# Selective-scan state-space block followed by a gated feed-forward network

A Trainium2 kernel in raw Bass, and a series of changes to it. Each change is traced through the code, then its result is given.

The first block walks 16 tiles of 512 tokens, alternating two batch rows, and each tile has 16 steps: four groups of four states times four channel groups. In each step the scalar engine writes `decay`, GpSimd writes `drive`, the vector engine scans them into `h`, and the tensor engine sums the states into `ysum` through an identity matmul. The projections, convolution and gates of the next tile and the output projection and normalisation of the previous tile are interleaved into the same steps. Counting semaphores such as `scanned`, `decay_done`, `drive_done` and `h_summed` order every reuse of a slot, while the sync queue broadcasts the B rows through DRAM and moves the token tiles. A second block then runs the gated feed-forward layers over the stored result.

## The inputs

The reference program's inputs, by name, type and shape:

~~~text
L0_attn_x: float32 [2, 4096, 256]
L0_attn_W_in: float32 [256, 1024]
L0_attn_b_in: float32 [1024]
L0_attn_conv_w: float32 [512, 1, 4]
L0_attn_conv_b: float32 [512]
L0_attn_W_x: float32 [512, 32]
L0_attn_b_x: float32 [32]
L0_attn_W_dt: float32 [512, 512]
L0_attn_b_dt: float32 [512]
L0_attn_A_log: float32 [512, 16]
L0_attn_D: float32 [512]
L0_attn_W_out: float32 [512, 256]
L0_attn_b_out: float32 [256]
L0_ffn_w1_w: float32 [1024, 256]
L0_ffn_w1_s: float32 [1024]
L0_ffn_w2_w: float32 [1024, 256]
L0_ffn_w2_s: float32 [1024]
L0_ffn_h1_w: float32 [1024, 1024]
L0_ffn_h1_s: float32 [1024]
L0_ffn_h2_w: float32 [1024, 1024]
L0_ffn_h2_s: float32 [1024]
L0_ffn_w3_w: float32 [256, 1024]
L0_ffn_w3_s: float32 [256]
~~~

## The kernel

This version passes the check below. Parts that the changes do not touch are left out, as marked.

~~~python
from contextlib import ExitStack
import concourse.bass as bass
from concourse import mybir
F32 = mybir.dt.float32
F32R = mybir.dt.float32r
ALU = mybir.AluOpType
ACT = mybir.ActivationFunctionType
P = 128
T = 512
TB = T // P
LN_EPS = 1e-5
EXP_LN = "natural_log_exp_and_others"
def mamba_block(nc, w, x, x1, b_scratch):
    NBATCH, SEQ, DM = x.shape
    DI, NS = w["A_log"].shape
    NTAP = w["conv_w"].shape[2]
    G = DI // P
    KM = DM // P
    Q = 4
    NQ = NS // Q
    STEPS = NQ * G
    S = SEQ // T
    NPROJ = 2 * G
    NFRONT = KM + NPROJ + 1 + G
    FB = 3
    DVE_HALVES = (1, 2, 4, 5, 6, 8, 11, 13)
    H_SLOTS = 3
    H_SLOT = [i % H_SLOTS for i in range(STEPS - 1)] + [1]
    H_BEFORE = [max(j for j in range(-STEPS, i) if H_SLOT[j] == H_SLOT[i]) for i in range(STEPS)]
    PROJ_STEPS = (1, 2, 5, 6)
    TAP_STEP = 3
    CONV_STEP = 4
    SILU_STEP = 8
    B_STEP = 9
    DT_STEP = 11
    Y_GROUPS = 2
    OUT_STEPS = (3, 4)
    RES_STEPS = (4, 5)
    NORM_STEP = 7
    ROOT_STEP = 8
    SCALE_STEP = 9
    X_STEP = 10
    assert NBATCH == 2 and NFRONT % FB == 0 and STEPS == 16 and NPROJ == 2 * len(PROJ_STEPS)
    ctx = ExitStack()
    with ctx:
        def sb(name, shape, dt=F32):
            return ctx.enter_context(nc.sbuf_tensor(name, shape, dt))
        def sem(name):
            return ctx.enter_context(nc.semaphore(name))
# ... lines 50 to 67 left out
        u = sb("u", [P, 2, G, T])
        zs = sb("zs", [P, 2, G, T])
        dt_raw = sb("dt_raw", [P, T])
        dt_exp = sb("dt_exp", [P, T])
        dt_ln = sb("dt_ln", [P, T])
        dt_tmp = sb("dt_tmp", [P, T])
        delta = sb("delta", [P, 2, G, T])
        du = sb("du", [P, 2, G, T])
        b_rows = xT[0:NS, 0, :]
        b_all = sb("b_all", [P, NS, T])
        decay = sb("decay", [P, 2, Q, T])
        drive = sb("drive", [P, 2, Q, T])
        h = sb("h", [P, H_SLOTS, Q, T])
        state = sb("state", [P, 2, G, NS])
        r = sb("r", [P, TB, DM])
        stats = sb("stats", [P, TB, 6])
        mv = sb("mv", [P, TB, 2])
        rs = sb("rs", [P, 4, TB])
        ysum = [ctx.enter_context(nc.psum_tensor(f"ysum{g}", [P, T], F32)) for g in range(G)]
        front = [ctx.enter_context(nc.psum_tensor(f"front{i}", [P, T], F32)) for i in range(FB)]
        attn = ctx.enter_context(nc.psum_tensor("attn", [P, 2, DM], F32))
# ... lines 89 to 93 left out
        x_loaded = [sem(f"x_loaded{b}") for b in range(2)]
        front_full = sem("front_full")
        front_evac = sem("front_evac")
        first_tap = sem("first_tap")
        conv_done = sem("conv_done")
        carried = sem("carried")
        gates = sem("gates")
        act_chain = sem("act_chain")
        dve_chain = sem("dve_chain")
        delta_done = sem("delta_done")
        du_done = sem("du_done")
        b_stored = sem("b_stored")
        b_loaded = [sem(f"b_loaded{q}") for q in range(NQ)]
        decay_done = sem("decay_done")
        drive_done = sem("drive_done")
        scanned = sem("scanned")
        saved = sem("saved")
        h_summed = sem("h_summed")
        halved = sem("halved")
        y_done = sem("y_done")
        y_evac = sem("y_evac")
        attn_full = sem("attn_full")
        x_used = sem("x_used")
        residual = sem("residual")
        rs_ln = sem("rs_ln")
# ... lines 119 to 123 left out
        SOFT = 4
# ... lines 125 to 139 left out
        WEIGHTS = 16 * len(weight_loads)
        def for_tiles(eng, body):
            for b in range(2):
                body(0, b)
            with eng.Fori(1, S - 1) as s:
                for b in range(2):
                    body(s, b)
            for b in range(2):
                body(S - 1, b)
        def is_first(s, b):
            return isinstance(s, int) and s == 0 and b == 0
        def is_last(s, b):
            return isinstance(s, int) and s == S - 1 and b == 1
        def wait(eng, semaphore, value):
            if not (isinstance(value, int) and value <= 0):
                eng.wait_ge(semaphore, value)
        @block.sync
        def _(sp):
            for dst, src in weight_loads:
                sp.dma_start(dst, src, allow_slow_non_contiguous=True).then_inc(weights_in, 16)
            def load_x(s, b):
                sp.dma_start(x_tok[:, b], x[b, bass.ds(s * T, T), :].rearrange("(c p) d -> p c d", p=P)
                             ).then_inc(x_loaded[b], 16)
            def move_b(n, between=lambda: None):
                for q in range(NQ):
                    wait(sp, b_loaded[q], 16 * n)
                wait(sp, front_evac, NFRONT * n + KM + NPROJ + 1)
                sp.dma_start(b_scratch, b_rows).then_inc(b_stored, 16)
                wait(sp, b_stored, 16 * n + 16)
                sp.sem_inc(sp_passed, 1)
                for q in range(NQ):
                    if q == NQ - 1:
                        between()
                    wait(sp, drive_done, 2 * (STEPS * (n - 1) + (q + 1) * G))
                    sp.dma_start(b_all[:, q * Q:(q + 1) * Q, :],
                                 b_scratch[q * Q:(q + 1) * Q, :].rearrange("(o n) t -> o n t", o=1)
                                 .broadcast_to([P, Q, T])).then_inc(b_loaded[q], 16)
            def store_x1(s, b, n):
                wait(sp, x1_ready, TB * n + TB)
                sp.sem_inc(sp_passed, 1)
                sp.dma_start(x1[b, bass.ds(s * T, T), :].rearrange("(c p) d -> p c d", p=P), r[:]
                             ).then_inc(x1_stored, 16)
            load_x(0, 0)
            load_x(0, 1)
            move_b(0)
            def tile(s, b):
                n = 2 * s + b
                if not is_first(s, b):
                    store_x1(s if b == 1 else s - 1, 1 - b, n - 1)
                if is_last(s, b):
                    return
                def next_x():
                    if not (isinstance(s, int) and s == S - 1):
                        wait(sp, x_used, n + 1)
                        sp.sem_inc(sp_passed, 1)
                        load_x(s + 1, b)
                move_b(n + 1, next_x)
            for_tiles(sp, tile)
            store_x1(S - 1, 1, 2 * S - 1)
            sp.wait_ge(x1_stored, 16 * 2 * S)
        @block.gpsimd
        def _(pool):
            nc.gpsimd.memset(ident[:], 0.0).then_inc(ident_zero, 1)
# ... lines 203 to 205 left out
            def tile(s, b):
                n = 2 * s + b
                for q in range(NQ):
                    pool.wait_ge(b_loaded[q], 16 * n + 16)
                    for g in range(G):
                        i = q * G + g
                        if q == 0:
                            pool.wait_ge(du_done, G * n + g + 1)
                        for k in range(0, Q, 2):
                            wait(pool, scanned, Q * (STEPS * n + i - 2) + k + 2)
                            nc.gpsimd.tensor_tensor(
                                drive[:, i % 2, k:k + 2], b_all[:, q * Q + k:q * Q + k + 2, :],
                                du[:, b, g:g + 1, :].broadcast_to([P, 2, T]), ALU.mult
                            ).then_inc(drive_done, 1)
            for_tiles(pool, tile)
        @block.scalar
        def _(act):
            act.wait_ge(weights_in, WEIGHTS)
            act.preload_act_table_set(EXP_LN)
            nc.scalar.activation(a_neg[:], a_log[:], ACT.Exp).then_inc(a_exp, 1)
            def evacuate(n, i, dst, bias=None):
                act.wait_ge(front_full, NFRONT * n + i + 1)
                rows = dst.shape[0]
                if bias is None:
                    nc.scalar.copy(dst, front[i % FB][:rows, :]).then_inc(front_evac, 1)
                else:
                    nc.scalar.activation(dst, front[i % FB][:rows, :], ACT.Identity, bias=bias
                                         ).then_inc(front_evac, 1)
            def front_part(n, b, i, half):
                if i == 0:
                    wait(act, b_stored, 16 * n)
                    evacuate(n, half, xT[:, half, :])
                elif i in PROJ_STEPS:
                    first = 2 * PROJ_STEPS.index(i)
                    if first == G:
                        wait(act, attn_full, 2 * (n - 1))
                    j = first + half
                    if j < G:
                        if j == 0:
                            wait(act, conv_done, G * n)
                        evacuate(n, KM + j, xh_pad[:, j, NTAP - 1:], b_in[:, j:j + 1])
                    else:
                        evacuate(n, KM + j, zs[:, b, j - G, :], b_in[:, j:j + 1])
                elif i in (TAP_STEP, TAP_STEP + 1):
                    g = 2 * (i - TAP_STEP) + half
                    act.wait_ge(front_evac, NFRONT * n + KM + g + 1)
                    act.wait_ge(carried, 2 * n + 2)
                    wait(act, y_done, G * (n - 1))
                    nc.scalar.activation(u[:, b, g, :], xh_pad[:, g, 0:T], ACT.Identity,
                                         bias=conv_b[:, g:g + 1], scale=conv_w[:, g, 0:1]
                                         ).then_inc(first_tap, 1)
                elif i == SILU_STEP and half == 1:
                    act.wait_ge(front_evac, NFRONT * n + KM + NPROJ)
                    nc.scalar.activation(zs[:, b], zs[:, b], ACT.Silu).then_inc(gates, 1)
                    act.wait_ge(conv_done, G * n + G)
                    nc.scalar.activation(u[:, b], u[:, b], ACT.Silu).then_inc(gates, 1)
                    act.preload_act_table_set(EXP_LN)
                elif i == B_STEP and half == 1:
                    evacuate(n, KM + NPROJ, b_rows, b_b[:])
                elif DT_STEP <= i < DT_STEP + G and half == 1:
                    g = i - DT_STEP
                    wait(act, delta_done, G * n + g)
                    evacuate(n, KM + NPROJ + 1 + g, dt_raw[:], b_dt[:, g:g + 1])
                    act.wait_ge(front_evac, NFRONT * n + KM + NPROJ + 2 + g)
                    link = SOFT * (G * n + g)
                    nc.scalar.activation(dt_ln[:], dt_raw[:], ACT.Abs).then_inc(act_chain, 1)
                    act.wait_ge(act_chain, link + 1)
                    nc.scalar.activation(dt_exp[:], dt_ln[:], ACT.Exp, scale=-1.0).then_inc(act_chain, 1)
                    act.wait_ge(act_chain, link + 2)
                    nc.scalar.activation(dt_tmp[:], dt_exp[:], ACT.Identity, bias=1.0).then_inc(act_chain, 1)
                    nc.scalar.activation(dt_ln[:], dt_exp[:], ACT.Ln, bias=1.0).then_inc(act_chain, 1)
# ... lines 277 to 279 left out
            def tail_part(n, i):
                if i == ROOT_STEP:
                    act.wait_ge(var_ready, n + 1)
                    nc.scalar.activation(rs[:, 1], rs[:, 0], ACT.Ln).then_inc(rs_ln, 1)
                    act.wait_ge(rs_ln, 2 * n + 1)
                    nc.scalar.activation(rs[:, 2], rs[:, 1], ACT.Exp, scale=-0.5).then_inc(rs_ln, 1)
            def tile(s, b):
                n = 2 * s + b
                for q in range(NQ):
                    for g in range(G):
                        i = q * G + g
                        if q == 0:
                            act.wait_ge(delta_done, G * n + g + 1)
                        wait(act, scanned, Q * (STEPS * n + i - 1))
                        if is_first(s, b) and i == 0:
                            act.wait_ge(a_ready, 1)
                        for k in range(Q):
                            st = q * Q + k
                            nc.scalar.activation(decay[:, i % 2, k], delta[:, b, g, :], ACT.Exp,
                                                 scale=a_neg[:, g, st:st + 1]).then_inc(decay_done, 1)
                            if k % 2 == 1 and i >= 1 and not is_last(s, b):
                                front_part(n + 1, 1 - b, i - 1, k // 2)
                        if not is_first(s, b):
                            tail_part(n - 1, i)
                if not is_last(s, b):
                    for half in range(2):
                        front_part(n + 1, 1 - b, STEPS - 1, half)
            for_tiles(act, tile)
            tail_part(2 * S - 1, ROOT_STEP)
        @block.tensor
        def _(pe):
            def free_bank(n, i):
                wait(pe, front_evac, NFRONT * n + i - FB + 1)
            def front_part(n, b, i, s_next):
                if i == 0:
                    pe.wait_ge(x_loaded[b], 16 * s_next + 16)
                    for k in range(KM):
                        free_bank(n, k)
                        for c in range(TB):
                            mm = nc.tensor.transpose(front[k % FB][:, c * P:(c + 1) * P],
                                                     x_tok[:, b, c, k * P:(k + 1) * P], ident[:])
                        mm.then_inc(front_full, 1)
                elif i in PROJ_STEPS:
                    if i == 1:
                        pe.wait_ge(front_evac, NFRONT * n + KM)
                    first = 2 * PROJ_STEPS.index(i)
                    for j in range(first, first + 2):
                        free_bank(n, KM + j)
                        for k in range(KM):
                            mm = nc.tensor.matmul(front[(KM + j) % FB][:], w_in[:, k, j * P:(j + 1) * P],
                                                  xT[:, k, :], start=(k == 0), stop=(k == KM - 1))
                        mm.then_inc(front_full, 1)
                elif i == B_STEP:
                    pe.wait_ge(gates, 2 * n + 2)
                    m = KM + NPROJ
                    free_bank(n, m)
                    for k in range(G):
                        mm = nc.tensor.matmul(front[m % FB][:NS, :], w_b[:, k, :], u[:, b, k, :],
                                              start=(k == 0), stop=(k == G - 1))
                    mm.then_inc(front_full, 1)
                elif DT_STEP <= i < DT_STEP + G:
                    g = i - DT_STEP
                    m = KM + NPROJ + 1 + g
                    free_bank(n, m)
                    for k in range(G):
                        mm = nc.tensor.matmul(front[m % FB][:], w_dt[:, k, g * P:(g + 1) * P], u[:, b, k, :],
                                              start=(k == 0), stop=(k == G - 1))
                    mm.then_inc(front_full, 1)
            def tail_part(n, b, i):
                if i in OUT_STEPS:
                    half = OUT_STEPS.index(i)
                    pe.wait_ge(y_done, G * n + G)
                    wait(pe, residual, 2 * n + half)
                    for c in range(2):
                        tb = 2 * half + c
                        for k in range(G):
                            mm = nc.tensor.matmul(attn[:, c, :], zs[:, b, k, tb * P:(tb + 1) * P], w_out[:, k, :],
                                                  start=(k == 0), stop=(k == G - 1))
                    mm.then_inc(attn_full, 1)
            pe.wait_ge(weights_in, WEIGHTS)
            pe.wait_ge(ident_ready, 1)
            for i in range(STEPS):
                front_part(0, 0, i, 0)
            def tile(s, b):
                n = 2 * s + b
                for q in range(NQ):
                    for g in range(G):
                        i = q * G + g
                        if not is_last(s, b):
                            front_part(n + 1, 1 - b, i, s + b)
                        if i in DVE_HALVES:
                            pe.wait_ge(halved, len(DVE_HALVES) * n + DVE_HALVES.index(i) + 1)
                            states = [h[:, H_SLOT[i], k, :] for k in range(Q // 2)]
                        else:
                            pe.wait_ge(scanned, Q * (STEPS * n + i + 1))
                            states = [h[:, H_SLOT[i], k, :] for k in range(Q)]
                        if q == 0:
                            wait(pe, y_evac, G * (n - 1) + g + 1)
                        for k, hk in enumerate(states):
                            mm = nc.tensor.matmul(ysum[g][:], ident[:], hk, start=(q == 0 and k == 0),
                                                  stop=(q == NQ - 1 and k == len(states) - 1))
                        mm.then_inc(h_summed, 1)
                        if not is_first(s, b):
                            tail_part(n - 1, 1 - b, i)
            for_tiles(pe, tile)
# ... lines 385 to 387 left out
        def _(dve):
            dve.wait_ge(weights_in, WEIGHTS)
            dve.wait_ge(a_exp, 1)
            nc.vector.memset(state[:], 0.0).then_inc(saved, 1)
            nc.vector.memset(carry[:], 0.0).then_inc(carried, 1)
            nc.vector.tensor_scalar(a_neg[:], a_neg[:], -1.0, None, ALU.mult).then_inc(a_ready, 1)
            def front_part(n, b, i, chain):
                if i == 0:
                    dve.wait_ge(carried, 2 * n + 1)
                    wait(dve, conv_done, G * n)
                    nc.vector.tensor_copy(xh_pad[:, :, 0:NTAP - 1], carry[:, b]).then_inc(carried, 1)
                if CONV_STEP <= i < CONV_STEP + G:
                    g = i - CONV_STEP
                    dve.wait_ge(first_tap, G * n + g + 1)
                    for t in range(1, NTAP):
                        if t > 1:
                            chain[0] += 1
                            dve.wait_ge(dve_chain, chain[0])
                        last = nc.vector.scalar_tensor_tensor(
                            u[:, b, g, :], xh_pad[:, g, t:t + T], conv_w[:, g, t:t + 1], u[:, b, g, :],
                            ALU.mult, ALU.add)
                        last.then_inc(conv_done if t == NTAP - 1 else dve_chain, 1)
                    if g == G - 1:
                        nc.vector.tensor_copy(carry[:, b], xh_pad[:, :, T:T + NTAP - 1]).then_inc(carried, 1)
                if DT_STEP + 1 <= i < DT_STEP + 1 + G:
                    g = i - DT_STEP - 1
                    dve.wait_ge(act_chain, SOFT * (G * n + g) + SOFT)
                    nc.vector.scalar_tensor_tensor(dt_exp[:], dt_tmp[:], -1.0, dt_exp[:],
                                                   ALU.add, ALU.subtract).then_inc(dve_chain, 1)
                    nc.vector.scalar_tensor_tensor(dt_ln[:], dt_raw[:], 0.0, dt_ln[:],
                                                   ALU.max, ALU.add).then_inc(dve_chain, 1)
                    chain[0] += 2
                    dve.wait_ge(dve_chain, chain[0])
                    nc.vector.tensor_tensor(delta[:, b, g, :], dt_ln[:], dt_exp[:], ALU.subtract
                                            ).then_inc(delta_done, 1)
                    dve.wait_ge(delta_done, G * n + g + 1)
                    nc.vector.tensor_tensor(du[:, b, g, :], delta[:, b, g, :], u[:, b, g, :], ALU.mult
                                            ).then_inc(du_done, 1)
            def tail_part(n, b, i, chain):
                for g in range(Y_GROUPS * i, min(Y_GROUPS * (i + 1), G)):
                    dve.wait_ge(h_summed, STEPS * n + STEPS)
                    nc.vector.scalar_tensor_tensor(u[:, b, g, :], u[:, b, g, :], d_skip[:, g:g + 1], ysum[g][:],
                                                   ALU.mult, ALU.add).then_inc(y_evac, 1)
                    dve.wait_ge(y_evac, G * n + g + 1)
                    nc.vector.tensor_tensor(zs[:, b, g, :], u[:, b, g, :], zs[:, b, g, :], ALU.mult).then_inc(y_done, 1)
                if i in RES_STEPS:
                    half = RES_STEPS.index(i)
                    dve.wait_ge(attn_full, 2 * n + half + 1)
                    dve.wait_ge(x_used, n + 1)
                    part = r[:, 2 * half:2 * half + 2, :]
                    nc.vector.tensor_tensor(part, attn[:], part, ALU.add).then_inc(residual, 1)
                if i == NORM_STEP:
                    dve.wait_ge(residual, 2 * n + 2)
                    for c in range(TB):
                        nc.vector.bn_stats(stats[:, c], r[:, c]).then_inc(dve_chain, 1)
                    chain[0] += TB
                    dve.wait_ge(dve_chain, chain[0])
                    dve.sem_inc(dve_passed, 1)
                    for c in range(TB):
                        nc.vector.bn_aggr(mv[:, c], stats[:, c]).then_inc(dve_chain, 1)
                    chain[0] += TB
                    dve.wait_ge(dve_chain, chain[0])
                    nc.vector.tensor_scalar(rs[:, 0], mv[:, :, 1], LN_EPS, None, ALU.add).then_inc(var_ready, 1)
                if i == SCALE_STEP:
                    dve.wait_ge(rs_ln, 2 * n + 2)
                    nc.vector.tensor_tensor(rs[:, 1], rs[:, 2], rs[:, 2], ALU.mult).then_inc(dve_chain, 1)
                    chain[0] += 1
                    dve.wait_ge(dve_chain, chain[0])
                    nc.vector.tensor_tensor(rs[:, 1], rs[:, 1], rs[:, 0], ALU.mult).then_inc(dve_chain, 1)
                    chain[0] += 1
                    dve.wait_ge(dve_chain, chain[0])
                    nc.vector.tensor_scalar(rs[:, 1], rs[:, 1], -0.5, 1.5, ALU.mult, ALU.add).then_inc(dve_chain, 1)
                    chain[0] += 1
                    dve.wait_ge(dve_chain, chain[0])
                    nc.vector.tensor_tensor(rs[:, 3], rs[:, 1], rs[:, 2], ALU.mult).then_inc(dve_chain, 1)
                    chain[0] += 1
                    dve.wait_ge(dve_chain, chain[0])
                    for c in range(TB):
                        nc.vector.tensor_scalar(r[:, c], r[:, c], mv[:, c, 0:1], rs[:, 3, c:c + 1],
                                                ALU.subtract, ALU.mult).then_inc(x1_ready, 1)
            FRONT_LINKS = G * (NTAP - 2) + 2 * G
            TAIL_LINKS = 2 * TB + 4
# ... lines 470 to 473 left out
            def tile(s, b):
                n = 2 * s + b
                start = FRONT_LINKS * (n + 1) + TAIL_LINKS * (0 if is_first(s, b) else (n - 1))
                chain = [start]
                for q in range(NQ):
                    for g in range(G):
                        i = q * G + g
                        wait(dve, h_summed, STEPS * n + H_BEFORE[i] + 1)
                        if q == 0 and g == 0:
                            dve.wait_ge(saved, 1 + STEPS * (n - 1) if not is_first(s, b) else 1)
                        for k in range(Q):
                            st = q * Q + k
                            if k % 2 == 0:
                                dve.wait_ge(drive_done, 2 * (STEPS * n + i) + k // 2 + 1)
                            dve.wait_ge(decay_done, Q * (STEPS * n + i) + k + 1)
                            nc.vector.tensor_tensor_scan(h[:, H_SLOT[i], k, :], decay[:, i % 2, k, :],
                                                         drive[:, i % 2, k, :], state[:, b, g, st:st + 1],
                                                         ALU.mult, ALU.add).then_inc(scanned, 1)
                        dve.wait_ge(scanned, Q * (STEPS * n + i + 1))
                        nc.vector.tensor_copy(state[:, b, g, q * Q:(q + 1) * Q], h[:, H_SLOT[i], :, T - 1]
                                              ).then_inc(saved, 1)
                        if i in DVE_HALVES:
                            dve.wait_ge(saved, STEPS * n + i + 2)
                            slot = H_SLOT[i]
                            nc.vector.tensor_tensor(h[:, slot, 0:Q // 2, :], h[:, slot, 0:Q // 2, :],
                                                    h[:, slot, Q // 2:Q, :], ALU.add).then_inc(halved, 1)
                        if not is_first(s, b):
                            tail_part(n - 1, 1 - b, i, chain)
                        if not is_last(s, b):
                            front_part(n + 1, 1 - b, i, chain)
                        if i == X_STEP:
                            wait(dve, x1_stored, 16 * n)
                            nc.vector.tensor_tensor(r[:], x_tok[:, b],
                                                    b_out[:].rearrange("p (o d) -> p o d", o=1)
                                                    .broadcast_to([P, TB, DM]), ALU.add).then_inc(x_used, 1)
            for_tiles(dve, tile)
            chain = [FRONT_LINKS * 2 * S + TAIL_LINKS * (2 * S - 1)]
            for i in range(STEPS):
                tail_part(2 * S - 1, 1, i, chain)
def ffn_block(nc, w, x1, out):
    NBATCH, SEQ, DM = x1.shape
    H = w["h1_w"].shape[0]
    KM = DM // P
    KH = H // P
    S = SEQ // T
    NT = NBATCH * S
    SET = 4
    STAGES = 6
    RAW = 4
    HALF = KH // 2
    OUT = HALF + 4
    NSETS = OUT + 1
# ... lines 526 to 528 left out
    TURNS = sum((kb + SET - 1) // SET for _, _, kb in pieces)
    ctx = ExitStack()
    with ctx:
        def sb(name, shape, dt=F32, stack=ctx):
            return stack.enter_context(nc.sbuf_tensor(name, shape, dt))
        def sem(name):
            return ctx.enter_context(nc.semaphore(name))
# ... lines 536 to 565 left out
        bank = [ctx.enter_context(nc.psum_tensor(f"bank{i}", [P, T], F32)) for i in range(2 * SET)]
# ... lines 567 to 576 left out
                def mode_sem(name):
                    return sem(f"{name}_{tag}")
# ... lines 579 to 603 left out
        block = ctx.enter_context(nc.Block())
        def wait(eng, semaphore, value):
            if not (isinstance(value, int) and value <= 0):
                eng.wait_ge(semaphore, value)
        def for_tiles(eng, body):
            for b in range(2):
                body(0, b)
            with eng.Fori(1, S - 1) as s:
                for b in range(2):
                    body(s, b)
            for b in range(2):
                body(S - 1, b)
        def is_last(s, b):
            return isinstance(s, int) and s == S - 1 and b == 1
        def banks(i, b):
            h = (i + b) % 2
            return bank[SET * h:SET * h + SET]
        def by_mode(eng, program):
            eng.wait_ge(flag_ready, 1)
            count = eng.value_load(flag[0:1, 0:1], min_val=0, max_val=1)
            with eng.If(count == 0):
# ... lines 625 to 659 left out
        def act_weights(m, q):
            for t, kept, turned in kept_weights(m):
                nc.scalar.wait_ge(q.turned, t + 1)
                nc.scalar.copy(kept, turned).then_inc(q.kept, 1)
        def nothing(m, q):
            pass
        load_weights = {nc.sync: sp_weights, nc.tensor: pe_weights, nc.scalar: act_weights, nc.vector: nothing}
        @block.sync
        def _(sp):
            for dst, src in ((s1, "w1_s"), (s2, "w2_s"), (s_h1, "h1_s"), (s_h2, "h2_s")):
                sp.dma_start(dst[:], w[src].rearrange("(k p) -> p k", p=P),
# ... lines 671 to 674 left out
            def program(m, q, parts):
                def load_x(s, b):
                    sp.dma_start(x_tok[:, b], x1[b, bass.ds(s * T, T), :].rearrange("(c p) d -> p c d", p=P)
                                 ).then_inc(q.x_loaded[b], 16)
                def tile(s, b):
                    n = 2 * s + b
                    sp.wait_ge(q.y_ready, TB * n + TB)
                    sp.sem_inc(q.sp_passed, 1)
                    sp.dma_start(out[b, bass.ds(s * T, T), :].rearrange("(c p) d -> p c d", p=P), r[:]
                                 ).then_inc(q.y_stored, 16)
                    if not (isinstance(s, int) and s == S - 1):
                        load_x(s + 1, b)
                load_x(0, 0)
                load_x(0, 1)
                for_tiles(sp, tile)
                sp.wait_ge(q.y_stored, 16 * NT)
            by_mode(sp, program)
        @block.gpsimd
        def _(pool):
            nc.gpsimd.memset(ident[:], 0.0).then_inc(ident_zero, 1)
            pool.wait_ge(ident_zero, 1)
            nc.gpsimd.affine_select(out=ident[:], in_=ident[:], compare_op=ALU.not_equal, fill=1.0,
                                    base=0, pattern=[[-1, P]], channel_multiplier=1).then_inc(ident_ready, 1)
        @block.tensor
        def _(pe):
            pe.wait_ge(ident_ready, 1)
            pe_weights(split, sems_split)
            pe.wait_ge(ones_ready, 1)
            pe.wait_ge(counted, 1)
            nc.tensor.matmul(bank[0][0:1, 0:1], differ_all[:], ones[:], start=True, stop=True
                             ).then_inc(count_full, 1)
            def program(m, q, parts):
                GATE_SETS = range(HALF)
                def free_set(n, i):
                    before, tile = (i - 2, n) if i >= 2 else (i - 2 + NSETS, n - 1)
                    if before in GATE_SETS:
                        wait(pe, q.dve_evac, (HALF + 1) * tile + before + 1)
                    elif before == OUT:
                        wait(pe, q.dve_evac, (HALF + 1) * tile + HALF + 1)
                    else:
                        wait(pe, q.act_evac, 4 * tile + before - HALF + 1)
                def product(dst, lhs, rhs, k, last_k):
                    for v in range(parts):
                        mm = nc.tensor.matmul(dst, lhs(v), rhs(v), start=(k == 0 and v == 0),
                                              stop=(k == last_k and v == parts - 1))
                    return mm
                def turn_x(b, s, target):
                    pe.wait_ge(q.x_loaded[b], 16 * s + 16)
                    for k in range(KM):
                        for c in range(TB):
# ... lines 725 to 727 left out
                if parts == 1:
                    pe.wait_ge(q.kept, TURNS)
                turn_x(0, 0, banks(OUT, 1)[2:4])
                def tile(s, b):
                    n = 2 * s + b
                    pe.wait_ge(q.xT_ready, KM * n + KM)
                    for i in range(HALF):
                        free_set(n, i)
                        for j in range(SET):
                            name, o = ("w1_w", "w2_w")[j % 2], 2 * i + j // 2
                            for k in range(KM):
                                mm = product(banks(i, b)[j][:],
                                             lambda v: m[name][:, k, o * P:(o + 1) * P],
                                             lambda v: m["xT"][:, v, k, :], k, KM - 1)
                        mm.then_inc(q.set_full, 1)
                    for layer, (name, src) in enumerate((("h1_w", "a"), ("h2_w", "b"))):
                        for half in range(2):
                            i = HALF + 2 * layer + half
                            free_set(n, i)
                            for k in range(KH):
                                if half == 0:
                                    block_ready(n, layer, k)
                                for j in range(SET):
                                    o = half * SET + j
                                    mm = product(banks(i, b)[j][:],
                                                 lambda v: m[name][:, k, o * P:(o + 1) * P],
                                                 lambda v: m[src][:, v, k, :], k, KH - 1)
                            mm.then_inc(q.set_full, 1)
                    free_set(n, OUT)
                    if not is_last(s, b):
                        turn_x(1 - b, s + b, banks(OUT, b)[2:4])
                    for k in range(KH):
                        block_ready(n, 2, k)
                        for c in range(TB):
                            for v in range(parts):
                                mm = nc.tensor.matmul(
                                    banks(OUT, b)[c // 2][:, (c % 2) * DM:(c % 2 + 1) * DM],
                                    m["a"][:, v, k, c * P:(c + 1) * P], m["w3_w"][:, k, :],
                                    start=(k == 0 and v == 0 and c % 2 == 0),
                                    stop=(k == KH - 1 and v == parts - 1), skip_group_check=True)
                    mm.then_inc(q.set_full, 1)
                def block_ready(n, layer, k):
                    if parts == 2:
                        pe.wait_ge(q.high, 3 * KH * n + KH * layer + k + 1)
                        pe.wait_ge(q.low, 3 * KH * n + KH * layer + k + 1)
                    elif layer == 0:
                        pe.wait_ge(q.gated, KH * n + k + 1)
                    else:
                        pe.wait_ge(q.raw, 2 * KH * n + KH * (layer - 1) + k + 1)
                for_tiles(pe, tile)
            by_mode(pe, program)
        @block.scalar
        def _(act):
            act_weights(split, sems_split)
            act.wait_ge(scales_in, 16 * 5)
            def program(m, q, parts):
                def tile(s, b):
                    n = 2 * s + b
                    def gate_high(o):
                        act.wait_ge(q.gated, KH * n + o + 1)
                        nc.scalar.copy(m["a"][:, 0, o, :], m["raw"][:, o % RAW, :]).then_inc(q.high, 1)
                    for i in range(HALF):
                        act.wait_ge(q.set_full, NSETS * n + i + 1)
                        for j in range(2):
                            o = 2 * i + j
                            wait(act, q.gated, KH * n + o - 1)
                            nc.scalar.activation(gate[:, j], banks(i, b)[2 * j][:], ACT.Silu,
                                                 scale=s1[:, o:o + 1]).then_inc(q.gate_ready, 1)
                        if parts == 2 and i > 0:
                            for j in range(2):
                                gate_high(2 * i - 2 + j)
                    if parts == 2:
                        for o in range(KH - 2, KH):
                            gate_high(o)
                    for layer, (dst, scale) in enumerate((("b", s_h1), ("a", s_h2))):
                        for half in range(2):
                            i = HALF + 2 * layer + half
                            act.wait_ge(q.set_full, NSETS * n + i + 1)
                            for j in range(SET):
                                o = half * SET + j
                                src = banks(i, b)[j][:]
                                if parts == 1:
                                    nc.scalar.activation(m[dst][:, 0, o, :], src, ACT.Gelu,
                                                         scale=scale[:, o:o + 1]).then_inc(q.raw, 1)
                                    continue
                                wait(act, q.low, 3 * KH * n + KH * (layer + 1) + o - RAW + 1)
                                nc.scalar.activation(m["raw"][:, o % RAW, :], src, ACT.Gelu,
                                                     scale=scale[:, o:o + 1]).then_inc(q.raw, 1)
                                nc.scalar.activation(m[dst][:, 0, o, :], src, ACT.Gelu,
                                                     scale=scale[:, o:o + 1]).then_inc(q.high, 1)
                            if parts == 2:
                                act.wait_ge(q.high, 3 * KH * n + KH * (layer + 1) + half * SET + SET)
                            act.wait_ge(q.raw, 2 * KH * n + KH * layer + half * SET + SET)
                            act.sem_inc(q.act_evac, 1)
                    act.wait_ge(q.var_ready, n + 1)
                    nc.scalar.activation(rs[:, 1], rs[:, 0], ACT.Sqrt).then_inc(q.root, 1)
# ... lines 824 to 826 left out
        def _(dve):
# ... lines 828 to 838 left out
            dve.wait_ge(count_full, 1)
            nc.vector.tensor_scalar(flag[:], bank[0][0:1, 0:1], 0.0, None, ALU.not_equal).then_inc(flag_ready, 1)
            dve.wait_ge(scales_in, 16 * 5)
            def program(m, q, parts):
                LINKS = 2 * TB + 1
                def x_parts(n, target):
                    dve.wait_ge(q.x_full, n + 1)
                    wait(dve, q.set_full, NSETS * (n - 1) + HALF)
                    for k in range(KM):
                        nc.vector.tensor_copy(m["xT"][:, 0, k, :], target[k][:]
                                              ).then_inc(q.xT_high if parts == 2 else q.xT_ready, 1)
                    if parts == 2:
                        for k in range(KM):
# ... lines 852 to 856 left out
                def low(n, layer, o, dst):
                    nc.vector.tensor_tensor(dst[:, 1, o, :], m["raw"][:, o % RAW, :],
                                            dst[:, 0, o, :].bitcast(F32), ALU.subtract).then_inc(q.low, 1)
                def tile(s, b):
                    n = 2 * s + b
                    def gate_low(o):
                        dve.wait_ge(q.high, 3 * KH * n + o + 1)
                        low(n, 0, o, m["a"])
# ... lines 865 to 902 left out
                    dve.sem_inc(q.dve_evac, 1)
                    nc.vector.tensor_tensor(r[:], r[:], x_tok[:, b], ALU.add).then_inc(q.o_added, 1)
                    dve.wait_ge(q.o_added, n + 1)
                    for c in range(TB):
# ... lines 907 to 912 left out
                    link = link + 2 * TB
                    nc.vector.tensor_scalar(rs[:, 0], mv[:, :, 1], LN_EPS, None, ALU.add).then_inc(q.var_ready, 1)
                    dve.wait_ge(q.root, n + 1)
                    nc.vector.reciprocal(rs[:, 2], rs[:, 1]).then_inc(q.chain, 1)
# ... lines 917 to 923 left out
def build(nc, ins, out):
    x = ins["L0_attn_x"]
    NBATCH, SEQ, DM = x.shape
    NS = ins["L0_attn_A_log"].shape[1]
    x1 = nc.dram_tensor("x1_scratch", (NBATCH, SEQ, DM), F32).ap()
    b_scratch = nc.dram_tensor("b_scratch", (NS, T), F32).ap()
    mamba_block(nc, {k[len("L0_attn_"):]: v for k, v in ins.items() if "attn" in k}, x, x1, b_scratch)
    ffn_block(nc, {k[len("L0_ffn_"):]: v for k, v in ins.items() if "ffn" in k}, x1, out)
_OUT = ((2, 4096, 256), "float32")
def kernel(**inputs):
# ... lines 934 to 939 left out
    for name in inputs:
        a = _np.ascontiguousarray(inputs[name])
        arrays[f"in_{name}"] = a
        ins[name] = nc.dram_tensor(f"in_{name}", a.shape, _mybir.dt.from_np(a.dtype), kind="ExternalInput").ap()
    out = nc.dram_tensor("out_0", _OUT[0], _mybir.dt.from_np(_np.dtype(_OUT[1])), kind="ExternalOutput").ap()
# ... lines 945 to 948 left out
~~~

## The check

Each version is built for the chip and then run in the instruction-level simulator with its race detector on. The run must end, and the outputs must be finite and agree with the reference within bounds. A version can fail by a data race (a PSUM bank conflict among them), a semaphore race, a deadlock, NaN or inf, wrong values, a read of memory that it has not written, or a refusal by the build. The simulator fills memory that was never written with NaN and refuses most reads of bytes that still belong to an earlier tile.

## Change 1, to the kernel above

~~~diff
--- before.py
+++ after.py
@@ -24,6 +24,8 @@
     NFRONT = KM + NPROJ + 1 + G
     FB = 3
     DVE_HALVES = (1, 2, 4, 5, 6, 8, 11, 13)
+    B_SLOTS = 3
+    B_SLOT = (0, 1, 2, 1)
     H_SLOTS = 3
     H_SLOT = [i % H_SLOTS for i in range(STEPS - 1)] + [1]
     H_BEFORE = [max(j for j in range(-STEPS, i) if H_SLOT[j] == H_SLOT[i]) for i in range(STEPS)]
@@ -74,8 +76,8 @@
         delta = sb("delta", [P, 2, G, T])
         du = sb("du", [P, 2, G, T])
         b_rows = xT[0:NS, 0, :]
-        b_all = sb("b_all", [P, NS, T])
-        decay = sb("decay", [P, 2, Q, T])
+        b_all = sb("b_all", [P, B_SLOTS * Q, T])
+        decay = sb("decay", [P, H_SLOTS, Q, T])
         drive = sb("drive", [P, 2, Q, T])
         h = sb("h", [P, H_SLOTS, Q, T])
         state = sb("state", [P, 2, G, NS])
@@ -160,20 +162,19 @@
             def load_x(s, b):
                 sp.dma_start(x_tok[:, b], x[b, bass.ds(s * T, T), :].rearrange("(c p) d -> p c d", p=P)
                              ).then_inc(x_loaded[b], 16)
-            def move_b(n, between=lambda: None):
+            def load_b(n, q):
+                before = max(j for j in range(-NQ, q) if B_SLOT[j] == B_SLOT[q])
+                wait(sp, drive_done, 2 * (STEPS * n + (before + 1) * G))
+                sp.dma_start(b_all[:, B_SLOT[q] * Q:(B_SLOT[q] + 1) * Q, :],
+                             b_scratch[q * Q:(q + 1) * Q, :].rearrange("(o n) t -> o n t", o=1)
+                             .broadcast_to([P, Q, T])).then_inc(b_loaded[q], 16)
+            def store_b(n):
                 for q in range(NQ):
                     wait(sp, b_loaded[q], 16 * n)
                 wait(sp, front_evac, NFRONT * n + KM + NPROJ + 1)
                 sp.dma_start(b_scratch, b_rows).then_inc(b_stored, 16)
                 wait(sp, b_stored, 16 * n + 16)
                 sp.sem_inc(sp_passed, 1)
-                for q in range(NQ):
-                    if q == NQ - 1:
-                        between()
-                    wait(sp, drive_done, 2 * (STEPS * (n - 1) + (q + 1) * G))
-                    sp.dma_start(b_all[:, q * Q:(q + 1) * Q, :],
-                                 b_scratch[q * Q:(q + 1) * Q, :].rearrange("(o n) t -> o n t", o=1)
-                                 .broadcast_to([P, Q, T])).then_inc(b_loaded[q], 16)
             def store_x1(s, b, n):
                 wait(sp, x1_ready, TB * n + TB)
                 sp.sem_inc(sp_passed, 1)
@@ -181,19 +182,24 @@
                              ).then_inc(x1_stored, 16)
             load_x(0, 0)
             load_x(0, 1)
-            move_b(0)
+            store_b(0)
+            for q in (0, 2, 1):
+                load_b(0, q)
             def tile(s, b):
                 n = 2 * s + b
+                load_b(n, 3)
                 if not is_first(s, b):
                     store_x1(s if b == 1 else s - 1, 1 - b, n - 1)
                 if is_last(s, b):
                     return
-                def next_x():
-                    if not (isinstance(s, int) and s == S - 1):
-                        wait(sp, x_used, n + 1)
-                        sp.sem_inc(sp_passed, 1)
-                        load_x(s + 1, b)
-                move_b(n + 1, next_x)
+                store_b(n + 1)
+                load_b(n + 1, 0)
+                load_b(n + 1, 2)
+                if not (isinstance(s, int) and s == S - 1):
+                    wait(sp, x_used, n + 1)
+                    sp.sem_inc(sp_passed, 1)
+                    load_x(s + 1, b)
+                load_b(n + 1, 1)
             for_tiles(sp, tile)
             store_x1(S - 1, 1, 2 * S - 1)
             sp.wait_ge(x1_stored, 16 * 2 * S)
@@ -214,7 +220,7 @@
                         for k in range(0, Q, 2):
                             wait(pool, scanned, Q * (STEPS * n + i - 2) + k + 2)
                             nc.gpsimd.tensor_tensor(
-                                drive[:, i % 2, k:k + 2], b_all[:, q * Q + k:q * Q + k + 2, :],
+                                drive[:, i % 2, k:k + 2], b_all[:, B_SLOT[q] * Q + k:B_SLOT[q] * Q + k + 2, :],
                                 du[:, b, g:g + 1, :].broadcast_to([P, 2, T]), ALU.mult
                             ).then_inc(drive_done, 1)
             for_tiles(pool, tile)
@@ -290,12 +296,12 @@
                         i = q * G + g
                         if q == 0:
                             act.wait_ge(delta_done, G * n + g + 1)
-                        wait(act, scanned, Q * (STEPS * n + i - 1))
+                        wait(act, scanned, Q * (STEPS * n + H_BEFORE[i] + 1))
                         if is_first(s, b) and i == 0:
                             act.wait_ge(a_ready, 1)
                         for k in range(Q):
                             st = q * Q + k
-                            nc.scalar.activation(decay[:, i % 2, k], delta[:, b, g, :], ACT.Exp,
+                            nc.scalar.activation(decay[:, H_SLOT[i], k], delta[:, b, g, :], ACT.Exp,
                                                  scale=a_neg[:, g, st:st + 1]).then_inc(decay_done, 1)
                             if k % 2 == 1 and i >= 1 and not is_last(s, b):
                                 front_part(n + 1, 1 - b, i - 1, k // 2)
@@ -486,7 +492,7 @@
                             if k % 2 == 0:
                                 dve.wait_ge(drive_done, 2 * (STEPS * n + i) + k // 2 + 1)
                             dve.wait_ge(decay_done, Q * (STEPS * n + i) + k + 1)
-                            nc.vector.tensor_tensor_scan(h[:, H_SLOT[i], k, :], decay[:, i % 2, k, :],
+                            nc.vector.tensor_tensor_scan(h[:, H_SLOT[i], k, :], decay[:, H_SLOT[i], k, :],
                                                          drive[:, i % 2, k, :], state[:, b, g, st:st + 1],
                                                          ALU.mult, ALU.add).then_inc(scanned, 1)
                         dve.wait_ge(scanned, Q * (STEPS * n + i + 1))
~~~

The change cuts `b_all` to three slots placed by `B_SLOT`, gives `decay` three slots placed by `H_SLOT`, and reorders the loads on the sync queue. Two things are to be checked: whether each `load_b` waits on `drive_done` for its slot's last reader without blocking work that reader needs, and whether the `scanned` wait through `H_BEFORE[i]` covers the last scan that read `decay[:, H_SLOT[i]]`.

`drive_done` rises by 2 a step, 8 a group and 32 a tile. For q = 0, 1, 2, 3 `before` is -4, -1, -2, 1, so the waits are 32n - 24, 32n, 32n - 8 and 32n + 16. These end groups 0, 3 and 2 of the tile before and group 1 of this tile, the last products taken from slots 0, 1, 2 and 1.

On the sync queue `load_b(n, 3)` needs groups 0 and 1, whose loads were issued earlier. `store_x1` needs vector step 9, in group 2, also issued. `store_b(n + 1)` and the loads after it need work of tile n, whose groups are all issued by then. No load waits for a product whose rows are queued behind it.

The scan reads `decay[:, H_SLOT[i]]`, and `H_BEFORE[i]` is by construction the previous step with that slot: step 12 of the tile before for i = 0, step 15 for i = 1, step 14 for i = 2, step 13 for i = 15. The scalar wait, 4 × (16n + `H_BEFORE[i]` + 1), counts all four of its scans. For n = 0 steps 0 to 2 skip it and fill fresh slots.

Verdict: it passes the check.

Result: the version passed the check.

## Change 2, to the kernel above

~~~diff
--- before.py
+++ after.py
@@ -24,9 +24,8 @@
     NFRONT = KM + NPROJ + 1 + G
     FB = 3
     DVE_HALVES = (1, 2, 4, 5, 6, 8, 11, 13)
-    H_SLOTS = 3
-    H_SLOT = [i % H_SLOTS for i in range(STEPS - 1)] + [1]
-    H_BEFORE = [max(j for j in range(-STEPS, i) if H_SLOT[j] == H_SLOT[i]) for i in range(STEPS)]
+    POOL_HALVES = ()
+    HALVES = tuple(sorted(DVE_HALVES + POOL_HALVES))
     PROJ_STEPS = (1, 2, 5, 6)
     TAP_STEP = 3
     CONV_STEP = 4
@@ -40,7 +39,7 @@
     ROOT_STEP = 8
     SCALE_STEP = 9
     X_STEP = 10
-    assert NBATCH == 2 and NFRONT % FB == 0 and STEPS == 16 and NPROJ == 2 * len(PROJ_STEPS)
+    assert NBATCH == 2 and NFRONT % FB == 0 and STEPS == 16 and len(HALVES) % 2 == 0 and NPROJ == 2 * len(PROJ_STEPS)
     ctx = ExitStack()
     with ctx:
         def sb(name, shape, dt=F32):
@@ -77,7 +76,8 @@
         b_all = sb("b_all", [P, NS, T])
         decay = sb("decay", [P, 2, Q, T])
         drive = sb("drive", [P, 2, Q, T])
-        h = sb("h", [P, H_SLOTS, Q, T])
+        h = sb("h", [P, 2, Q, T])
+        pairs = sb("pairs", [P, 2, Q // 2, T])
         state = sb("state", [P, 2, G, NS])
         r = sb("r", [P, TB, DM])
         stats = sb("stats", [P, TB, 6])
@@ -109,7 +109,8 @@
         scanned = sem("scanned")
         saved = sem("saved")
         h_summed = sem("h_summed")
-        halved = sem("halved")
+        dve_halved = sem("dve_halved")
+        pool_halved = sem("pool_halved")
         y_done = sem("y_done")
         y_evac = sem("y_evac")
         attn_full = sem("attn_full")
@@ -148,6 +149,16 @@
                 body(S - 1, b)
         def is_first(s, b):
             return isinstance(s, int) and s == 0 and b == 0
+        def wait_halved(eng, n, i):
+            steps, halved = (DVE_HALVES, dve_halved) if i in DVE_HALVES else (POOL_HALVES, pool_halved)
+            wait(eng, halved, len(steps) * n + steps.index(i) + 1)
+        def wait_pair_slot(eng, n, i):
+            j = HALVES.index(i) - 2
+            before, tile = (HALVES[j], n) if j >= 0 else (HALVES[j + len(HALVES)], n - 1)
+            wait(eng, h_summed, STEPS * tile + before + 1)
+        def halve(eng, i):
+            slot = HALVES.index(i) % 2
+            return eng.tensor_tensor(pairs[:, slot], h[:, i % 2, 0:Q // 2, :], h[:, i % 2, Q // 2:Q, :], ALU.add)
         def is_last(s, b):
             return isinstance(s, int) and s == S - 1 and b == 1
         def wait(eng, semaphore, value):
@@ -367,12 +378,12 @@
                         i = q * G + g
                         if not is_last(s, b):
                             front_part(n + 1, 1 - b, i, s + b)
-                        if i in DVE_HALVES:
-                            pe.wait_ge(halved, len(DVE_HALVES) * n + DVE_HALVES.index(i) + 1)
-                            states = [h[:, H_SLOT[i], k, :] for k in range(Q // 2)]
+                        if i in HALVES:
+                            wait_halved(pe, n, i)
+                            states = [pairs[:, HALVES.index(i) % 2, k, :] for k in range(Q // 2)]
                         else:
                             pe.wait_ge(scanned, Q * (STEPS * n + i + 1))
-                            states = [h[:, H_SLOT[i], k, :] for k in range(Q)]
+                            states = [h[:, i % 2, k, :] for k in range(Q)]
                         if q == 0:
                             wait(pe, y_evac, G * (n - 1) + g + 1)
                         for k, hk in enumerate(states):
@@ -478,7 +489,11 @@
                 for q in range(NQ):
                     for g in range(G):
                         i = q * G + g
-                        wait(dve, h_summed, STEPS * n + H_BEFORE[i] + 1)
+                        before, m = ((i - 2), n) if i >= 2 else (i - 2 + STEPS, n - 1)
+                        if before in HALVES:
+                            wait_halved(dve, m, before)
+                        else:
+                            wait(dve, h_summed, STEPS * m + before + 1)
                         if q == 0 and g == 0:
                             dve.wait_ge(saved, 1 + STEPS * (n - 1) if not is_first(s, b) else 1)
                         for k in range(Q):
@@ -486,17 +501,15 @@
                             if k % 2 == 0:
                                 dve.wait_ge(drive_done, 2 * (STEPS * n + i) + k // 2 + 1)
                             dve.wait_ge(decay_done, Q * (STEPS * n + i) + k + 1)
-                            nc.vector.tensor_tensor_scan(h[:, H_SLOT[i], k, :], decay[:, i % 2, k, :],
+                            nc.vector.tensor_tensor_scan(h[:, i % 2, k, :], decay[:, i % 2, k, :],
                                                          drive[:, i % 2, k, :], state[:, b, g, st:st + 1],
                                                          ALU.mult, ALU.add).then_inc(scanned, 1)
                         dve.wait_ge(scanned, Q * (STEPS * n + i + 1))
-                        nc.vector.tensor_copy(state[:, b, g, q * Q:(q + 1) * Q], h[:, H_SLOT[i], :, T - 1]
+                        nc.vector.tensor_copy(state[:, b, g, q * Q:(q + 1) * Q], h[:, i % 2, :, T - 1]
                                               ).then_inc(saved, 1)
                         if i in DVE_HALVES:
-                            dve.wait_ge(saved, STEPS * n + i + 2)
-                            slot = H_SLOT[i]
-                            nc.vector.tensor_tensor(h[:, slot, 0:Q // 2, :], h[:, slot, 0:Q // 2, :],
-                                                    h[:, slot, Q // 2:Q, :], ALU.add).then_inc(halved, 1)
+                            wait_pair_slot(dve, n, i)
+                            halve(nc.vector, i).then_inc(dve_halved, 1)
                         if not is_first(s, b):
                             tail_part(n - 1, 1 - b, i, chain)
                         if not is_last(s, b):
~~~

The change returns `h` to two slots and writes the halved states to a new two-slot buffer, `pairs`. Two things are to be checked: whether waiting on `dve_halved` for halved steps and `h_summed` for the others covers every reader of `h[:, i % 2]` before the next scan, and whether `wait_pair_slot` names the matmuls that last read the `pairs` slot, across tiles too.

`h[:, i % 2]` was last filled at step `i - 2`. If that step is in `HALVES`, the tensor engine reads only `pairs`, so its readers are the `state` copy and the halving add, and `dve_halved` 8m + index + 1 ends the add. If it is not, the matmuls read all four states and `h_summed` 16m + `before` + 1 ends them. The `state` copy is vector work with the whole of step `i - 1` queued after it, including a wait on that step's four scans. The Trainium skill, "PSUM — Partial Sum Buffer", states that VectorE's queue is strict FIFO, so the copy is over. Steps 0 and 1 look back to 14 and 15, both unhalved, and skip the wait for n = 0.

`HALVES` has eight entries and `pairs` slots follow index parity. The slot's last use is two entries back; entries 0 and 1 look back to entries 6 and 7, steps 11 and 13 of tile n - 1, which keep parity because eight is even. `h_summed` 16 × tile + `before` + 1 is raised by the last matmul of that step, before the new add is issued.

Verdict: it passes the check.

Result: the version passed the check.

## Change 3, on top of change 2

~~~diff
--- before.py
+++ after.py
@@ -26,7 +26,7 @@
     DVE_HALVES = (1, 2, 4, 5, 6, 8, 11, 13)
     POOL_HALVES = ()
     HALVES = tuple(sorted(DVE_HALVES + POOL_HALVES))
-    PROJ_STEPS = (1, 2, 5, 6)
+    PROJ_STEPS = (1, 2, 7, 8)
     TAP_STEP = 3
     CONV_STEP = 4
     SILU_STEP = 8
@@ -97,7 +97,8 @@
         first_tap = sem("first_tap")
         conv_done = sem("conv_done")
         carried = sem("carried")
-        gates = sem("gates")
+        u_gated = sem("u_gated")
+        z_gated = sem("z_gated")
         act_chain = sem("act_chain")
         dve_chain = sem("dve_chain")
         delta_done = sem("delta_done")
@@ -242,6 +243,9 @@
                 else:
                     nc.scalar.activation(dst, front[i % FB][:rows, :], ACT.Identity, bias=bias
                                          ).then_inc(front_evac, 1)
+            def gate_z(n, b):
+                act.wait_ge(front_evac, NFRONT * n + KM + NPROJ)
+                nc.scalar.activation(zs[:, b], zs[:, b], ACT.Silu).then_inc(z_gated, 1)
             def front_part(n, b, i, half):
                 if i == 0:
                     wait(act, b_stored, 16 * n)
@@ -265,11 +269,11 @@
                     nc.scalar.activation(u[:, b, g, :], xh_pad[:, g, 0:T], ACT.Identity,
                                          bias=conv_b[:, g:g + 1], scale=conv_w[:, g, 0:1]
                                          ).then_inc(first_tap, 1)
-                elif i == SILU_STEP and half == 1:
-                    act.wait_ge(front_evac, NFRONT * n + KM + NPROJ)
-                    nc.scalar.activation(zs[:, b], zs[:, b], ACT.Silu).then_inc(gates, 1)
+                if i == SILU_STEP and half == 1:
                     act.wait_ge(conv_done, G * n + G)
-                    nc.scalar.activation(u[:, b], u[:, b], ACT.Silu).then_inc(gates, 1)
+                    nc.scalar.activation(u[:, b], u[:, b], ACT.Silu).then_inc(u_gated, 1)
+                    if not (isinstance(n, int) and n == 0):
+                        gate_z(n - 1, 1 - b)
                     act.preload_act_table_set(EXP_LN)
                 elif i == B_STEP and half == 1:
                     evacuate(n, KM + NPROJ, b_rows, b_b[:])
@@ -310,6 +314,9 @@
                                                  scale=a_neg[:, g, st:st + 1]).then_inc(decay_done, 1)
                             if k % 2 == 1 and i >= 1 and not is_last(s, b):
                                 front_part(n + 1, 1 - b, i - 1, k // 2)
+                        if is_last(s, b) and i == SILU_STEP + 1:
+                            gate_z(n, b)
+                            act.preload_act_table_set(EXP_LN)
                         if not is_first(s, b):
                             tail_part(n - 1, i)
                 if not is_last(s, b):
@@ -341,7 +348,7 @@
                                                   xT[:, k, :], start=(k == 0), stop=(k == KM - 1))
                         mm.then_inc(front_full, 1)
                 elif i == B_STEP:
-                    pe.wait_ge(gates, 2 * n + 2)
+                    pe.wait_ge(u_gated, n + 1)
                     m = KM + NPROJ
                     free_bank(n, m)
                     for k in range(G):
@@ -440,6 +447,7 @@
                     nc.vector.scalar_tensor_tensor(u[:, b, g, :], u[:, b, g, :], d_skip[:, g:g + 1], ysum[g][:],
                                                    ALU.mult, ALU.add).then_inc(y_evac, 1)
                     dve.wait_ge(y_evac, G * n + g + 1)
+                    dve.wait_ge(z_gated, n + 1)
                     nc.vector.tensor_tensor(zs[:, b, g, :], u[:, b, g, :], zs[:, b, g, :], ALU.mult).then_inc(y_done, 1)
                 if i in RES_STEPS:
                     half = RES_STEPS.index(i)
~~~

The change moves the gate projections to steps 7 and 8, splits `gates` into `u_gated` and `z_gated`, and runs the `zs` Silu a tile later. Two things are to be checked: whether `gate_z` runs once per tile, after `zs` is evacuated and before its `y_done` product, and whether the new branches run both the projection and the `u` Silu at step 8 without a circular wait.

Tile n's gate projections are fronts 6 to 9, so their last evacuation brings `front_evac` to 15n + 10, the value `gate_z` waits for. Front step 8 of tile n + 1 runs in scalar step 9 of tile n and calls `gate_z` for tile n, with tile n's half of `zs`. The front of tile 0 skips the call, and the last tile, which has no next front, takes the branch `is_last(s, b) and i == SILU_STEP + 1`. Each tile is gated once, bringing `z_gated` to n + 1, and the vector product, in tail steps 0 and 1, waits for that count.

At i = 8 `elif i in PROJ_STEPS` evacuates j = 6 and 7. The new `if` opens a second chain, so half 1 also reaches the `u` Silu. The evacuations need `front_full` from tensor front step 8, queued ahead of the B projection that waits for `u_gated`. The Silu needs `conv_done` from vector front step 7, whose taps come from scalar front steps 3 and 4. Every wait points to earlier work, so nothing closes a circle.

Verdict: it passes the check.

Result: the version passed the check.

## Change 4, on top of change 1

~~~diff
--- before.py
+++ after.py
@@ -296,7 +296,7 @@
                         i = q * G + g
                         if q == 0:
                             act.wait_ge(delta_done, G * n + g + 1)
-                        wait(act, scanned, Q * (STEPS * n + H_BEFORE[i] + 1))
+                        wait(act, scanned, Q * (STEPS * n + i - 1))
                         if is_first(s, b) and i == 0:
                             act.wait_ge(a_ready, 1)
                         for k in range(Q):
~~~

The change makes the scalar engine wait on `scanned` through step `i - 2`, instead of through `H_BEFORE[i]`, before it writes `decay`. Two things are to be checked: whether step `i - 2` is no earlier than `H_BEFORE[i]` at every `i`, steps 0, 1 and 15 included, and whether the scans of step `i - 2` can finish without any scalar work queued behind this wait.

`H_BEFORE` is -4, -1, -2 for steps 0, 1, 2, then `i - 3` through step 14, and 13 at step 15. Against these `i - 2` is -2, -1, 0, then one step later through 14, and 13. It is never the smaller. The vector engine raises `scanned` in step order, so 4 × (16n + i - 1) counts the four scans of `H_BEFORE[i]`, the last readers of `decay[:, H_SLOT[i]]`.

Before this wait the scalar queue holds `decay` through step `i - 1`, the next tile's front through step `i - 2`, and the tail through step `i - 1`. The scans of step `i - 2` need their own `decay`, already queued; `drive`, which asks for scans of step `i - 4`; and tensor step `i - 4` or earlier, whose front needs evacuations and gates from scalar front steps no later than its own.

Vector work ahead of those scans ends at step `i - 3`. There, conv step 4 + g needs taps from front steps 3 and 4, the delta part of step 12 + g needs front step 11 + g, and step 9 needs the root of tail step 8. All of these are queued earlier, so the wait is always met.

Verdict: it passes the check.

Result: the version passed the check.

## Change 5, to the kernel above

~~~diff
--- before.py
+++ after.py
@@ -290,7 +290,7 @@
                         i = q * G + g
                         if q == 0:
                             act.wait_ge(delta_done, G * n + g + 1)
-                        wait(act, scanned, Q * (STEPS * n + i - 1))
+                        wait(act, scanned, Q * (STEPS * n + H_BEFORE[i] + 1))
                         if is_first(s, b) and i == 0:
                             act.wait_ge(a_ready, 1)
                         for k in range(Q):
~~~

The change makes the scalar engine wait on `scanned` through `H_BEFORE[i]`, instead of through step `i - 2`, before it writes `decay[:, i % 2]`. Two things are to be checked: whether the scan of step `H_BEFORE[i]` is no earlier than the last scan that read `decay[:, i % 2]`, and whether the negative entries of `H_BEFORE` cover that reader across the tile boundary.

`decay` still has two slots, written and scanned as `decay[:, i % 2, k]`, so the last scan that read the slot of step i is that of step `i - 2`. `H_BEFORE` follows the three slots of `h`: it is `i - 3` for steps 3 to 14. The awaited step is one earlier than the reader.

The negative entries are -4, -1 and -2 for steps 0, 1 and 2. Step 0 should cover step 14 of the tile before and covers step 12. Step 2 should cover step 0 of its own tile, yet its value is 4 × (16n - 2 + 1), which for n = 0 is -4, and `wait` drops it.

So in the first tile the scalar engine writes `decay[:, 0, 0]` at step 0 and again at step 2 with no wait on `scanned`. In between it waits for `delta_done`, `b_stored` and `front_full`; none follows from `decay_done` of step 0 or from its scans. The second write is unordered against the first and against the scan that consumes it: a data race on `decay`.

Verdict: it fails with a data race.

Result: the version failed with a data race.

~~~text
RaceCondition: Single-core race (core 0)
WRITE(decay) without proper synchronization with prior op WRITE(decay) which is Activation instruction #39, but this WRITE is only synchronized with Activation instructions through #36.
Prior Instruction I-1095 : ACT Activation wait:S[a_ready]>=1 out=[dt.float32@decay_set:[[4096, 128], [1, 512]]] in=[dt.float32@delta_set:[[4096, 128], [1, 512]], 0, dt.float32@a_neg_set:[[64, 128], [1, 1]], 0] func=ActivationFunctionType.Exp  update:S[decay_done]++1
Current Instruction I-1111 : ACT Activation wait:S[delta_done]>=3 out=[dt.float32@decay_set:[[4096, 128], [1, 512]]] in=[dt.float32@delta_set+1024:[[4096, 128], [1, 512]], 0, dt.float32@a_neg_set+32:[[64, 128], [1, 1]], 0] func=ActivationFunctionType.Exp  update:S[decay_done]++1
~~~
